# A change to a kernel

A Trainium2 kernel in Tile for eight cores. Each change is traced through the code before it is run; then its result is given, and at the end why.

## The inputs

The reference program's inputs, by name, type and shape, before any split over the cores:

~~~text
x: bfloat16 [8, 256, 48, 48]
L0_conv_W: bfloat16 [512, 256]
L0_conv_bias: bfloat16 [512]
L1_conv_norm_w: bfloat16 [2, 256]
L1_conv_norm_b: bfloat16 [2, 256]
L1_conv_in_proj_w: bfloat16 [2, 1024, 256]
L1_conv_conv_w: bfloat16 [2, 512, 4]
L1_conv_conv_b: bfloat16 [2, 512]
L1_conv_x_proj_w: bfloat16 [2, 48, 512]
L1_conv_dt_proj_w: bfloat16 [2, 512, 16]
L1_conv_dt_proj_b: bfloat16 [2, 512]
L1_conv_A_log: bfloat16 [2, 512, 16]
L1_conv_D_param: bfloat16 [2, 512]
L1_conv_out_proj_w: bfloat16 [2, 256, 512]
~~~

## The kernel

This version passes the check below.

~~~python
from concourse import mybir
import concourse.bass as bass
F32 = mybir.dt.float32
BF16 = mybir.dt.bfloat16
F16 = mybir.dt.float16
ACT = mybir.ActivationFunctionType
ALU = mybir.AluOpType
L = 2304
NB = 18
C = 256
DI = 512
NS = 16
CHUNKS = [(0, 384), (384, 896), (896, 1408), (1408, 1920), (1920, 2304)]
SG = 4
def input_shard_spec():
    return {"x": (("core_a", "core_b", "hbm"), None, None, None)}
def kernel(tc, ins, outs):
    nc = tc.nc
    with tc.sbuf_pool(name="const", bufs=1) as const, tc.tile_pool(
        name="dram", bufs=1, space=bass.MemoryType.DRAM
    ) as dram:
        with tc.block(schedule_with_timeline_sim=True):
            _body(tc, nc, ins, outs, const, dram)
def _body(tc, nc, ins, outs, const, dram):
    V, S, G, T = nc.vector, nc.scalar, nc.gpsimd, nc.tensor
    ident = const.tile([128, 128], BF16, name="ident")
    ident16 = const.tile([128, 128], F16, name="ident16")
    for t in (ident, ident16):
        G.memset(t[:], 1.0)
        G.affine_select(out=t[:], in_=t[:], pattern=[[-1, 128]], compare_op=ALU.is_equal,
                        fill=0.0, base=0, channel_multiplier=1)
    cen = const.tile([128, 2, 256], BF16, name="cen")
    G.memset(cen[:], -1.0 / 256)
    for a in range(2):
        G.affine_select(out=cen[:, a, a * 128:a * 128 + 128], in_=cen[:, a, a * 128:a * 128 + 128],
                        pattern=[[-1, 128]], compare_op=ALU.not_equal, fill=255.0 / 256, base=0,
                        channel_multiplier=1)
    gmat = const.tile([128, 128], F32, name="gmat")
    G.memset(gmat[:], 0.125)
    gv = gmat[:].rearrange("p (g j) -> p g j", j=8)
    G.affine_select(out=gv, in_=gv, pattern=[[-8, 16], [0, 8]], compare_op=ALU.is_ge,
                    fill=0.0, base=0, channel_multiplier=1)
    G.affine_select(out=gv, in_=gv, pattern=[[8, 16], [0, 8]], compare_op=ALU.is_ge,
                    fill=0.0, base=7, channel_multiplier=-1)
    ones = const.tile([1, 128], BF16, name="ones")
    V.memset(ones[:], 1.0)
    onec = const.tile([128, 1], BF16, name="onec")
    V.memset(onec[:], 1.0)
    onef = const.tile([128, 1], F32, name="onef")
    V.memset(onef[:], 1.0)
    onesq = const.tile([128, 128], BF16, name="onesq")
    V.memset(onesq[:], 1.0)
    eps5 = const.tile([128, 1], F32, name="eps5")
    V.memset(eps5[:], 1e-5)
    warm = const.tile([128, 1], F32, name="warm")
    S.activation(out=warm[:], in_=eps5[:], func=ACT.Ln)
    tid = const.tile([1, NB], F32, name="tid")
    for nt in range(NB):
        V.memset(tid[:, nt:nt + 1], 32.0 + nt)
    m102 = const.tile([1, 1], F32, name="m102")
    V.memset(m102[:], -1.02)
    mone = const.tile([128, 1], F32, name="mone")
    V.memset(mone[:], -1.0)
    mhalf = const.tile([128, 8], F32, name="mhalf")
    V.memset(mhalf[:], -0.5)
    x1 = const.tile([128, 2, L], F32, name="x1")
    bst1 = const.tile([128, 2, 9, 6], F32, name="bst1")
    gsc = const.tile([128, 2, 2, 2], F32, name="gsc")
    def gn_coeffs(bst, stage, wk, pp):
        mv = wk.tile([128, 2, 3], F32, name="mv", tag="mv")
        for a in range(2):
            V.bn_aggr(out=mv[:, a, 0:2], in_=bst[:, a, :, :].rearrange("p n s -> p (n s)"))
        V.tensor_tensor(out=mv[:, :, 2], in0=mv[:, :, 0], in1=mv[:, :, 0], op=ALU.mult)
        pg = pp.tile([128, 6], F32, name="pg", tag="tr", bufs=2)
        T.matmul(out=pg[:], lhsT=gmat[:], rhs=mv[:].rearrange("p a s -> p (a s)"), start=True, stop=True)
        gm = wk.tile([128, 2, 3], F32, name="gm", tag="gm")
        V.tensor_copy(out=gm[:].rearrange("p a s -> p (a s)"), in_=pg[:])
        var = wk.tile([128, 2, 2], F32, name="var", tag="var")
        V.scalar_tensor_tensor(out=var[:, :, 0], in0=gm[:, :, 1], scalar=1e-5, in1=gm[:, :, 2], op0=ALU.add, op1=ALU.add)
        V.tensor_tensor(out=var[:, :, 1], in0=gm[:, :, 0], in1=gm[:, :, 0], op=ALU.mult)
        V.tensor_tensor(out=var[:, :, 0], in0=var[:, :, 0], in1=var[:, :, 1], op=ALU.subtract)
        G.tensor_tensor(out=gsc[:, stage, :, 0], in0=var[:, :, 0], in1=mhalf[:, 0:2], op=ALU.pow)
        V.scalar_tensor_tensor(out=gsc[:, stage, :, 1], in0=gm[:, :, 0], scalar=-1.0, in1=gsc[:, stage, :, 0],
                               op0=ALU.mult, op1=ALU.mult)
    dds = [dram.tile([4, 128 * 2049], BF16, name=f"dd{q}") for q in range(2)]
    Wt = []
    with tc.sbuf_pool(name="s0", bufs=1) as p0, tc.psum_pool(name="ps0", bufs=1) as pp0:
        x_sb = p0.tile([128, 2, L], BF16, name="x_sb")
        xin = ins["x"][0].rearrange("c h w -> c (h w)").rearrange("(a p) t -> p a t", p=128)
        for a in range(2):
            (nc.sync if a == 0 else nc.scalar).dma_start(out=x_sb[:, a, :], in_=xin[:, a, :])
        wn = p0.tile([128, 4, 256], BF16, name="wn")
        nc.sync.dma_start(out=wn[:], in_=ins["L0_conv_W"].rearrange("(a p) c -> p a c", p=128))
        wb = p0.tile([1, 512], BF16, name="wb")
        nc.sync.dma_start(out=wb[:], in_=ins["L0_conv_bias"].rearrange("(a f) -> a f", a=1))
        bpb = p0.tile([128, 2], BF16, name="bpb")
        nc.scalar.dma_start(out=bpb[:], in_=ins["L0_conv_bias"][256:512].rearrange("(a p) -> p a", p=128))
        bp = p0.tile([128, 2], F32, name="bp")
        G.tensor_copy(out=bp[:], in_=bpb[:])
        wT = p0.tile([128, 2, 512], BF16, name="wT")
        for h in range(2):
            pt = pp0.tile([128, 512], BF16, name="pt", tag="tr", bufs=2)
            for a in range(4):
                T.transpose(out=pt[:, a * 128:(a + 1) * 128], in_=wn[:, a, h * 128:(h + 1) * 128], identity=ident[:])
            V.tensor_copy(out=wT[:, h, :], in_=pt[:])
        bst0 = p0.tile([128, 2, 6, 6], F32, name="bst0")
        for a in range(2):
            for j in range(6):
                V.bn_stats(out=bst0[:, a, j, :], in_=x_sb[:, a, j * 384:(j + 1) * 384])
        gn_coeffs(bst0, 0, p0, pp0)
        xg = p0.tile([128, 2, L], F16, name="xg")
        for a in range(2):
            V.tensor_scalar(out=xg[:, a, :], in0=x_sb[:, a, :], scalar1=gsc[:, 0, a, 0:1],
                            scalar2=gsc[:, 0, a, 1:2], op0=ALU.mult, op1=ALU.add)
        feat = p0.tile([128, NB, 256], BF16, name="feat")
        phT = p0.tile([128, 2, L], F16, name="phT")
        CH = [(j * 512, min(512, L - j * 512)) for j in range(5)]
        pos = x1
        rn = p0.tile([128, L], F32, name="rn", tag="E", bufs=3)
        for t0, w in CH:
            sq = p0.tile([128, 2, 512], BF16, name="sq", tag="sq", bufs=2)
            for a in range(2):
                pf = pp0.tile([128, 512], F32, name="pf", tag="S", bufs=5)
                for h in range(2):
                    T.matmul(out=pf[:, :w], lhsT=wT[:, h, 256 + a * 128:384 + a * 128], rhs=xg[:, h, t0:t0 + w],
                             start=(h == 0), stop=(h == 1))
                S.activation(out=sq[:, a, :w], in_=pf[:, :w], func=ACT.Square, bias=bp[:, a:a + 1])
                V.tensor_scalar(out=pos[:, a, t0:t0 + w], in0=pf[:, :w], scalar1=bp[:, a:a + 1], scalar2=None,
                                op0=ALU.add)
            pq = pp0.tile([128, 512], F32, name="pq", tag="tr", bufs=2)
            for a in range(2):
                T.matmul(out=pq[:, :w], lhsT=onesq[:], rhs=sq[:, a, :w], start=(a == 0), stop=(a == 1))
            V.tensor_scalar(out=rn[:, t0:t0 + w], in0=pq[:, :w], scalar1=1e-24, scalar2=None, op0=ALU.max)
        S.activation(out=rn[:], in_=rn[:], func=ACT.Ln)
        for t0, w in CH:
            S.activation(out=rn[:, t0:t0 + w], in_=rn[:, t0:t0 + w], func=ACT.Exp, scale=-0.5)
            for a in range(2):
                V.tensor_tensor(out=phT[:, a, t0:t0 + w], in0=pos[:, a, t0:t0 + w], in1=rn[:, t0:t0 + w], op=ALU.mult)
        late0 = p0.tile([128, 1], F32, name="late0")
        V.tensor_scalar(out=late0[:], in0=rn[:, 0:1], scalar1=0.0, scalar2=None, op0=ALU.mult)
        def features():
            for b2 in range(NB // 2):
                pf = pp0.tile([128, 2, 256], F32, name="pff", tag="tr", bufs=2)
                for b in range(2):
                    tb = b2 * 2 + b
                    for h in range(2):
                        T.matmul(out=pf[:, b, :], lhsT=xg[:, h, tb * 128:(tb + 1) * 128], rhs=wT[:, h, 0:256],
                                 start=(h == 0), stop=False)
                    T.matmul(out=pf[:, b, :], lhsT=ones[:], rhs=wb[:, 0:256], start=False, stop=True)
                S.copy(out=feat[:, b2 * 2:b2 * 2 + 2, :], in_=pf[:])
                yield
        def weights():
          for l in range(2):
            d = {}
            wl = p0.tile([128, 8, 256], BF16, name=f"wl{l}", tag="wl")
            nc.sync.dma_start(out=wl[:], in_=ins["L1_conv_in_proj_w"][l].rearrange("(a p) c -> p a c", p=128))
            cw = p0.tile([128, 4, 4], BF16, name="cw", tag="cw")
            nc.sync.dma_start(out=cw[:], in_=ins["L1_conv_conv_w"][l].rearrange("(a p) k -> p a k", p=128))
            cwf = p0.tile([128, 4, 4], F32, name="cwf", tag="cwf")
            G.tensor_copy(out=cwf[:], in_=cw[:])
            d["wc"] = const.tile([128, 2, 4, 512], BF16, name=f"wc{l}")
            d["wz"] = const.tile([128, 2, 512], BF16, name=f"wz{l}")
            for k in range(4):
                wk_ = p0.tile([128, 4, 256], BF16, name="wk", tag="wk", bufs=2)
                for i in range(4):
                    G.tensor_scalar(out=wk_[:, i, :], in0=wl[:, i, :], scalar1=cwf[:, i, k:k + 1], scalar2=1.0,
                                    op0=ALU.mult, op1=ALU.mult)
                for h in range(2):
                    pt = pp0.tile([128, 512], BF16, name="pt", tag="tr", bufs=2)
                    for i in range(4):
                        T.transpose(out=pt[:, i * 128:(i + 1) * 128], in_=wk_[:, i, h * 128:(h + 1) * 128],
                                    identity=ident[:])
                    S.copy(out=d["wc"][:, h, k, :], in_=pt[:])
                    yield
            for h in range(2):
                pt = pp0.tile([128, 512], BF16, name="pt", tag="tr", bufs=2)
                for i in range(4):
                    T.transpose(out=pt[:, i * 128:(i + 1) * 128], in_=wl[:, 4 + i, h * 128:(h + 1) * 128],
                                identity=ident[:])
                S.copy(out=d["wz"][:, h, :], in_=pt[:])
                yield
            ow = p0.tile([128, 2, 512], BF16, name="ow", tag="ow")
            nc.sync.dma_start(out=ow[:], in_=ins["L1_conv_out_proj_w"][l].rearrange("(a p) d -> p a d", p=128))
            d["ow"] = const.tile([128, 4, 256], BF16, name=f"owT{l}")
            for a in range(2):
                pt = pp0.tile([128, 512], F32, name="pt", tag="tr", bufs=2)
                for i in range(4):
                    src = [(a, ident[:])] if l else [(e, cen[:, e, a * 128:(a + 1) * 128]) for e in range(2)]
                    for k, (e, m) in enumerate(src):
                        T.matmul(out=pt[:, i * 128:(i + 1) * 128], lhsT=ow[:, e, i * 128:(i + 1) * 128], rhs=m,
                                 start=(k == 0), stop=(k == len(src) - 1))
                S.copy(out=d["ow"][:, :, a * 128:(a + 1) * 128], in_=pt[:].rearrange("p (i c) -> p i c", i=4))
                yield
            xp = p0.tile([48, 512], BF16, name="xp", tag="xp")
            nc.sync.dma_start(out=xp[:], in_=ins["L1_conv_x_proj_w"][l])
            d["xp"] = const.tile([128, 4, 48], BF16, name=f"xpT{l}")
            pt = pp0.tile([128, 4, 48], BF16, name="pt", tag="tr", bufs=2)
            for i in range(4):
                T.transpose(out=pt[:, i, :], in_=xp[:, i * 128:(i + 1) * 128], identity=ident[:48, :48])
            S.copy(out=d["xp"][:], in_=pt[:])
            yield
            dtn = p0.tile([128, 4, 16], BF16, name="dtn", tag="dtn")
            nc.sync.dma_start(out=dtn[:], in_=ins["L1_conv_dt_proj_w"][l].rearrange("(a p) r -> p a r", p=128))
            d["dtw"] = const.tile([16, 512], BF16, name=f"dtT{l}")
            pt = pp0.tile([16, 512], BF16, name="pt", tag="tr", bufs=2)
            for i in range(4):
                T.transpose(out=pt[:, i * 128:(i + 1) * 128], in_=dtn[:, i, :], identity=ident[:])
            S.copy(out=d["dtw"][:], in_=pt[:])
            yield
            al = p0.tile([128, 4, 16], BF16, name="al", tag="al")
            nc.sync.dma_start(out=al[:], in_=ins["L1_conv_A_log"][l].rearrange("(a p) s -> p a s", p=128))
            d["A"] = const.tile([128, 4, 16], F32, name=f"A{l}")
            S.activation(out=d["A"][:], in_=al[:], func=ACT.Exp, bias=late0[:])
            G.tensor_scalar(out=d["A"][:], in0=d["A"][:], scalar1=-1.0, scalar2=None, op0=ALU.mult)
            vec = p0.tile([128, 16], BF16, name="vec", tag="vec")
            for j, (nm, n) in enumerate((("conv_b", 4), ("dt_proj_b", 4), ("D_param", 4), ("norm_w", 2), ("norm_b", 2))):
                off = [0, 4, 8, 12, 14][j]
                nc.sync.dma_start(out=vec[:, off:off + n],
                                  in_=ins["L1_conv_" + nm][l].rearrange("(a p) -> p a", p=128))
            d["vec"] = const.tile([128, 16], F32, name=f"vec{l}")
            G.tensor_copy(out=d["vec"][:], in_=vec[:])
            d["dD"] = const.tile([128, 4, 128], BF16, name=f"dD{l}")
            for i in range(4):
                G.tensor_scalar(out=d["dD"][:, i, :], in0=ident[:], scalar1=d["vec"][:, 8 + i:9 + i], scalar2=1.0,
                                op0=ALU.mult, op1=ALU.mult)
            d["xn"] = const.tile([128, 2, L + 3], BF16, name=f"xn{l}")
            G.memset(d["xn"][:, :, 0:3], 0.0)
            d["hl"] = const.tile([128, 4, 16], F32, name=f"hl{l}")
            Wt.append(d)
            yield
        NG = 2
        W = NG * 128
        fl = p0.tile([1, NB], F32, name="fl")
        PTs = {}
        live = {}
        def av(ng, part=None):
            PT = PTs[ng]
            lo, hi = (0, W) if part is None else (part * 128, part * 128 + 128)
            n0 = ng * W + lo
            w = hi - lo
            po = pp0.tile([128, 2, W], F32, name="po", tag="av", bufs=1)
            for a in range(2):
                for mb in range(NB):
                    T.matmul(out=po[:, a, :w], lhsT=feat[:, mb, a * 128:(a + 1) * 128], rhs=PT[:, mb, lo:hi],
                             start=(mb == 0), stop=(mb == NB - 1))
            V.tensor_tensor(out=x1[:, :, n0:n0 + w], in0=po[:, :, :w], in1=x_sb[:, :, n0:n0 + w], op=ALU.add)
            if part != 0:
                for a in range(2):
                    V.bn_stats(out=bst1[:, a, ng, :], in_=x1[:, a, ng * W:(ng + 1) * W])
        def sums(ng):
            PT = PTs[ng]
            pt1 = pp0.tile([1, W], F32, name="pt1", tag="tr", bufs=2)
            for mb in range(NB):
                T.matmul(out=pt1[:], lhsT=onec[:], rhs=PT[:, mb, :], start=(mb == 0), stop=(mb == NB - 1))
            jk = p0.tile([1, W], F32, name="jk", tag="jk", bufs=2)
            for b in range(NG):
                sl = slice(b * 128, b * 128 + 128)
                S.activation(out=jk[:, sl], in_=pt1[:, sl], func=ACT.Relu, bias=m102[:],
                             accum_out=fl[:, ng * NG + b:ng * NG + b + 1])
        def to_PT(nt, P, rs, into=None):
            ng, b = divmod(nt, NG)
            if into is None and b == 0:
                PTs[ng] = p0.tile([128, NB, W], BF16, name="PT", tag="PT", bufs=3)
            rs_ = p0.tile([128, 1], F32, name="rs_", tag="rs_", bufs=2)
            G.tensor_tensor(out=rs_[:], in0=rs, in1=mone[:], op=ALU.pow)
            dg = p0.tile([128, 128], BF16, name="dg", tag="dg", bufs=2)
            G.tensor_scalar(out=dg[:], in0=ident[:], scalar1=rs_[:], scalar2=1.0, op0=ALU.mult, op1=ALU.mult)
            for mg in range(5):
                k = min(4, NB - mg * 4)
                pt = pp0.tile([128, 512], F32, name="ptm", tag="tr", bufs=2)
                for q in range(k):
                    mb = mg * 4 + q
                    T.matmul(out=pt[:, q * 128:(q + 1) * 128], lhsT=P[:, mb * 128:(mb + 1) * 128],
                             rhs=dg[:], start=True, stop=True)
                ev = V.tensor_copy if nt >= NB - 1 and mg % 2 else S.copy
                PT, c0 = into or (PTs[ng], b * 128)
                ev(out=PT[:, mg * 4:mg * 4 + k, c0:c0 + 128],
                   in_=pt[:, :k * 128].rearrange("p (q n) -> p q n", q=k))
        def sim(nt, j, tok=None):
            tok = slice(nt * 128, (nt + 1) * 128) if tok is None else tok
            w = min(512, L - j * 512)
            ps = pp0.tile([128, 512], F32, name="ps", tag="S", bufs=5)
            for h in range(2):
                T.matmul(out=ps[:, :w], lhsT=phT[:, h, tok],
                         rhs=phT[:, h, j * 512:j * 512 + w], start=(h == 0), stop=(h == 1))
            return ps, w
        def softmax16(m16):
            nb_ = p0.tile([128, 1], F32, name="nb", tag="nb", bufs=3)
            e16 = p0.tile([128, 16], F32, name="e16", tag="e16", bufs=3)
            sm = p0.tile([128, 1], F32, name="sm", tag="sm", bufs=3)
            V.tensor_scalar(out=nb_[:], in0=m16[:, 0:1], scalar1=-1.0, scalar2=None, op0=ALU.mult)
            S.activation(out=e16[:], in_=m16[:], func=ACT.Exp, bias=nb_[:], accum_out=sm[:])
            return nb_, e16, sm
        def front(nt):
            cand = p0.tile([128, NB, 8], F32, name="cand", tag="cand", bufs=2)
            cf = cand[:].rearrange("p c e -> p (c e)")
            banks = []
            for j in range(5):
                ps, w = sim(nt, j)
                banks.append((ps, w))
                nc_ = w // 128
                pv = ps[:, :w].rearrange("p (k c) -> p c k", c=nc_)
                for c in range(nc_):
                    V.max(out=cand[:, j * 4 + c, :], in_=pv[:, c, :])
            m16 = p0.tile([128, 16], F32, name="m16", tag="m16", bufs=3)
            V.max(out=m16[:, 0:8], in_=cf)
            c2 = p0.tile([128, NB * 8], F32, name="c2", tag="c2", bufs=1)
            V.match_replace(out=c2[:], in_to_replace=m16[:, 0:8], in_values=cf, imm_value=-1e30)
            V.max(out=m16[:, 8:16], in_=c2[:])
            nb_, e16, sm = softmax16(m16)
            E = p0.tile([128, L], F32, name="E", tag="E", bufs=3)
            for j, (ps, w) in enumerate(banks):
                S.activation(out=E[:, j * 512:j * 512 + w], in_=ps[:, :w], func=ACT.Exp, bias=nb_[:])
            live[nt] = (E, e16, sm)
        def back(nt):
            E, e16, sm = live.pop(nt)
            P = p0.tile([128, L], BF16, name="P", tag="P", bufs=2)
            if nt < NB - 2:
                M = p0.tile([128, L], BF16, name="M", tag="M", bufs=2)
                V.tensor_scalar(out=M[:], in0=E[:], scalar1=e16[:, 15:16], scalar2=None, op0=ALU.is_ge)
                G.tensor_tensor(out=P[:], in0=E[:], in1=M[:], op=ALU.mult)
            else:
                ac = p0.tile([128, 5], F32, name="ac", tag="ac", bufs=2)
                for j in range(5):
                    sl = slice(j * 512, min(L, j * 512 + 512))
                    V.scalar_tensor_tensor(out=P[:, sl], in0=E[:, sl], scalar=e16[:, 15:16], in1=E[:, sl],
                                           op0=ALU.is_ge, op1=ALU.mult, accum_out=ac[:, j:j + 1])
            to_PT(nt, P, sm[:])
            if nt >= NB - 2:
                r1 = p0.tile([128, 1], F32, name="r1", tag="r1", bufs=2)
                V.tensor_reduce(out=r1[:], in_=ac[:], axis=mybir.AxisListType.X, op=ALU.add)
                V.scalar_tensor_tensor(out=r1[:], in0=sm[:], scalar=-1.02, in1=r1[:], op0=ALU.mult, op1=ALU.add)
                V.tensor_scalar(out=flt[:, nt - NB + 2:nt - NB + 3], in0=r1[:], scalar1=0.0, scalar2=None, op0=ALU.max)
        zero = p0.tile([128, 2049], BF16, name="zero", tag="sq", bufs=2)
        G.memset(zero[:], 0.0)
        for q in range(2):
            for b in range(4):
                nc.sync.dma_start(out=dds[q][b, :].rearrange("(k x) -> k x", x=2049), in_=zero[:])
        wgen = weights()
        fgen = features()
        flt = p0.tile([128, 2], F32, name="flt")
        for nt in range(NB):
            front(nt)
            for _ in range(5 if nt else 1):
                next(fgen, None)
            if nt == NB - 1:
                av(NB // NG - 2)
                sums(NB // NG - 2)
            if nt >= 1:
                back(nt - 1)
            if nt >= 3 and (nt - 3) % NG == NG - 1:
                av((nt - 3) // NG)
                sums((nt - 3) // NG)
            if nt >= 2:
                for _ in range(2):
                    next(wgen, None)
        for _ in wgen:
            pass
        av(NB // NG - 1, 0)
        back(NB - 1)
        av(NB // NG - 1, 1)
        pz = pp0.tile([1, 2], F32, name="pz", tag="tr", bufs=2)
        T.matmul(out=pz[:], lhsT=onef[:], rhs=flt[:], start=True, stop=True)
        V.tensor_copy(out=fl[:, NB - 2:NB], in_=pz[:])
        V.tensor_scalar(out=fl[:], in0=fl[:], scalar1=0.0, scalar2=None, op0=ALU.is_gt)
        V.tensor_tensor(out=fl[:], in0=fl[:], in1=tid[:], op=ALU.mult)
        flm = p0.tile([1, 1], F32, name="flm")
        V.tensor_reduce(out=flm[:], in_=fl[:], axis=mybir.AxisListType.X, op=ALU.add)
        fli = p0.tile([1, 1], mybir.dt.int32, name="fli")
        V.tensor_copy(out=fli[:], in_=flm[:])
        flag = nc.values_load(fli[:], min_val=0, max_val=NB * 32 + NB * NB)
        def exact(tile_id):
            tok = bass.ds(tile_id * 128, 128)
            PT = p0.tile([128, NB, W], BF16, name="PT", tag="PT", bufs=3)
            Ss = p0.tile([128, L], F32, name="Ss", tag="E", bufs=3)
            cand = p0.tile([128, 5, 8], F32, name="cand5", tag="cand", bufs=2)
            for j in range(5):
                ps, w = sim(0, j, tok)
                V.max(out=cand[:, j, :], in_=ps[:, :w])
                S.copy(out=Ss[:, j * 512:j * 512 + w], in_=ps[:, :w])
            m16 = p0.tile([128, 16], F32, name="m16", tag="m16", bufs=3)
            V.max(out=m16[:, 0:8], in_=cand[:].rearrange("p c e -> p (c e)"))
            S2 = p0.tile([128, L], F32, name="S2", tag="E", bufs=3)
            V.match_replace(out=S2[:], in_to_replace=m16[:, 0:8], in_values=Ss[:], imm_value=-1e30)
            V.max(out=m16[:, 8:16], in_=S2[:])
            nb_, e16, sm = softmax16(m16)
            E = p0.tile([128, L], BF16, name="Eb", tag="M", bufs=2)
            S.activation(out=E[:], in_=Ss[:], func=ACT.Exp, bias=nb_[:])
            V.match_replace(out=S2[:], in_to_replace=m16[:, 8:16], in_values=S2[:], imm_value=-1e30)
            P = p0.tile([128, L], BF16, name="P", tag="P", bufs=2)
            for j in range(5):
                sl = slice(j * 512, min(L, j * 512 + 512))
                V.scalar_tensor_tensor(out=P[:, sl], in0=S2[:, sl], scalar=-1e29, in1=E[:, sl],
                                       op0=ALU.is_le, op1=ALU.mult)
            to_PT(0, P, sm[:], (PT, 0))
            po = pp0.tile([128, 2, W], F32, name="po", tag="av", bufs=1)
            for a in range(2):
                for mb in range(NB):
                    T.matmul(out=po[:, a, :128], lhsT=feat[:, mb, a * 128:(a + 1) * 128],
                             rhs=PT[:, mb, 0:128], start=(mb == 0), stop=(mb == NB - 1))
            V.tensor_tensor(out=x1[:, :, tok], in0=po[:, :, :128], in1=x_sb[:, :, tok], op=ALU.add)
            ng = tile_id // NG
            for a in range(2):
                V.bn_stats(out=bst1[:, a, bass.ds(ng, 1), :], in_=x1[:, a, bass.ds(ng * W, W)])
        with tc.If(flag != 0):
            with tc.If(flag < 64) as one:
                exact(nc.s_assert_within(
                    flag - 32, 0, NB - 1,
                    skip_runtime_bounds_check_because="32 <= flag < 32 + NB when one tile is flagged"))
            with one.Else():
                with tc.For_i(0, NB, 1) as each:
                    exact(each)
        gn_coeffs(bst1, 1, p0, pp0)
    with tc.sbuf_pool(name="s1", bufs=1) as p1, tc.psum_pool(name="ps1", bufs=1) as pp1:
        ygs = {}
        fr = {}
        def frontend(l, ci):
            d = Wt[l]
            t0, t1 = CHUNKS[ci]
            n = t1 - t0
            nb = n // 128
            first = l == 0 and ci == 0
            f = fr[(l, ci)] = dict(n=n, nb=nb, Cb=[], dB=[])
            rstd = p1.tile([128, 4, 2], F32, name="rstd", tag="rstd", bufs=2)
            jk2 = p1.tile([128, 256], BF16, name="jk2", tag="jk2", bufs=1)
            xnT = p1.tile([128, 4, 256], BF16, name="xnT", tag="xnT", bufs=1)
            if l == 0:
                xg1 = p1.tile([128, 2, 512], BF16, name="xg1", tag="xg1", bufs=1)
                for a in range(2):
                    S.activation(out=xg1[:, a, :n], in_=x1[:, a, t0:t1], func=ACT.Identity,
                                 scale=gsc[:, 1, a, 0:1], bias=gsc[:, 1, a, 1:2])
            srcs = []
            for b in range(nb):
                if b % 2 == 0:
                    src2 = pp1.tile([128, 2, 256], F32, name="src", tag="misc", bufs=2)
                src = src2[:, b % 2, :]
                srcs.append(src)
                if l == 0:
                    for a in range(2):
                        T.matmul(out=src, lhsT=xg1[:, a, b * 128:(b + 1) * 128], rhs=cen[:, a, :],
                                 start=(a == 0), stop=(a == 1))
                else:
                    yg = ygs[(0, ci)]
                    for i in range(4):
                        T.matmul(out=src, lhsT=yg[:, i, b * 128:(b + 1) * 128], rhs=Wt[0]["ow"][:, i, :],
                                 start=(i == 0), stop=(i == 3))
            yield
            for b in range(nb):
                S.activation(out=jk2[:], in_=srcs[b], func=ACT.Square, accum_out=rstd[:, b, 1:2])
            G.tensor_scalar(out=rstd[:, :nb, 1], in0=rstd[:, :nb, 1], scalar1=1.0 / 256, scalar2=1e-5,
                            op0=ALU.mult, op1=ALU.add)
            G.tensor_tensor(out=rstd[:, :nb, 0], in0=rstd[:, :nb, 1], in1=mhalf[:, 0:nb], op=ALU.pow)
            yield
            for b in range(nb):
                S.activation(out=xnT[:, b, :], in_=srcs[b], func=ACT.Copy, scale=rstd[:, b, 0:1])
            for a in range(2):
                pt = pp1.tile([128, 512], BF16, name="ptx", tag="misc", bufs=2)
                for b in range(nb):
                    T.transpose(out=pt[:, b * 128:(b + 1) * 128], in_=xnT[:, b, a * 128:(a + 1) * 128],
                                identity=ident[:])
                S.activation(out=d["xn"][:, a, 3 + t0:3 + t1], in_=pt[:, :n], func=ACT.Identity,
                             scale=d["vec"][:, 12 + a:13 + a], bias=d["vec"][:, 14 + a:15 + a])
            yield
            v = p1.tile([128, 4, 512], BF16, name="v", tag="v", bufs=1)
            xz = p1.tile([128, 8, 512], BF16, name="xz", tag="xz", bufs=2)
            xc = f["xc"] = xz[:, 0:4, :]
            zs = f["zs"] = xz[:, 4:8, :]
            for i in range(4):
                pc = pp1.tile([128, 512], F32, name="pc", tag="misc", bufs=2)
                m = 0
                for k in range(4):
                    for h in range(2):
                        T.matmul(out=pc[:, :n], lhsT=d["wc"][:, h, k, i * 128:(i + 1) * 128],
                                 rhs=d["xn"][:, h, t0 + k:t1 + k], start=(m == 0), stop=(m == 7))
                        m += 1
                if first and i % 2:
                    V.tensor_scalar(out=v[:, i, :n], in0=pc[:, :n], scalar1=d["vec"][:, i:i + 1], scalar2=None,
                                    op0=ALU.add)
                else:
                    S.activation(out=v[:, i, :n], in_=pc[:, :n], func=ACT.Identity, bias=d["vec"][:, i:i + 1])
                yield
            def zmm(i):
                pc = pp1.tile([128, 512], F32, name="pz", tag="misc", bufs=2)
                for h in range(2):
                    T.matmul(out=pc[:, :n], lhsT=d["wz"][:, h, i * 128:(i + 1) * 128],
                             rhs=d["xn"][:, h, 3 + t0:3 + t1], start=(h == 0), stop=(h == 1))
                return pc
            pz = [zmm(0), zmm(1)]
            S.activation(out=xc[:, :, :n], in_=v[:, :, :n], func=ACT.Silu)
            for i in range(4):
                S.activation(out=zs[:, i, :n], in_=pz[i][:, :n], func=ACT.Silu)
                if i < 2:
                    pz.append(zmm(i + 2))
            yield
            px = pp1.tile([48, 512], F32, name="px", tag="misc", bufs=2)
            for i in range(4):
                T.matmul(out=px[:, :n], lhsT=d["xp"][:, i, :], rhs=xc[:, i, :n], start=(i == 0), stop=(i == 3))
            xd = p1.tile([48, 512], BF16, name="xd", tag="xd", bufs=2)
            S.copy(out=xd[:, :n], in_=px[:, :n])
            cd = dram.tile([16, n], BF16, name=f"cd{l}_{ci}")
            nc.sync.dma_start(out=cd[:], in_=xd[32:48, :n])
            BT = p1.tile([128, 4, 16], BF16, name="BT", tag="BT", bufs=2)
            pb = pp1.tile([128, 4, 16], F32, name="pb", tag="misc", bufs=2)
            for b in range(nb):
                for i in range(4):
                    T.matmul(out=pb[:, b, :], lhsT=xc[:, i, b * 128:(b + 1) * 128], rhs=d["xp"][:, i, 16:32],
                             start=(i == 0), stop=(i == 3))
            S.copy(out=BT[:, :nb, :], in_=pb[:, :nb, :])
            if not first:
                dflat = dds[(ci + l) % 2]
                for b in range(nb):
                    nc.sync.dma_start(out=dflat[b, :].rearrange("(k x) -> k x", x=2049)[:, 0:2048:128], in_=BT[:, b, :])
                dd = dflat[:, 0:128 * 2048].rearrange("b (k x) -> k b x", x=2048)
            dt = f["dt"] = p1.tile([128, 4, 512], BF16, name="dt", tag="dt", bufs=2)
            for i in range(4):
                pd = pp1.tile([128, 512], F32, name="pd", tag="misc", bufs=2)
                T.matmul(out=pd[:, :n], lhsT=d["dtw"][:, i * 128:(i + 1) * 128], rhs=xd[0:16, :n],
                         start=True, stop=True)
                S.activation(out=dt[:, i, :n], in_=pd[:, :n], func=ACT.Softplus, bias=d["vec"][:, 4 + i:5 + i])
            yield
            for sg in range(NS // SG):
                cb = p1.tile([128, SG, 512], BF16, name="cb", tag="cb", bufs=5)
                nc.sync.dma_start(
                    out=cb[:, :, :n],
                    in_=cd[sg * SG:(sg + 1) * SG, :].rearrange("(o s) t -> o s t", o=1).to_broadcast([128, SG, n]))
                f["Cb"].append(cb)
                db = p1.tile([128, 4, SG, 128], BF16, name="db", tag="db", bufs=6)
                if first:
                    for b in range(nb):
                        G.affine_select(
                            out=db[:, b, :, :],
                            in_=BT[:, b, sg * SG:(sg + 1) * SG].unsqueeze(2).to_broadcast([128, SG, 128]),
                            pattern=[[0, SG], [1, 128]], compare_op=ALU.is_equal, fill=0.0, base=0,
                            channel_multiplier=-1)
                else:
                    nc.sync.dma_start(out=db[:, :nb, :, :],
                                      in_=dd[:, 0:nb, 0:2048].rearrange("k b (s t) -> k b s t", t=128)
                                      [:, :, sg * SG:(sg + 1) * SG, :])
                f["dB"].append(db)
            yield
            uT = f["uT"] = p1.tile([128, 4, 512], BF16, name="uT", tag="uT", bufs=2)
            u = p1.tile([128, 4, 512], BF16, name="u", tag="v", bufs=1)
            V.tensor_tensor(out=u[:, :, :n], in0=dt[:, :, :n], in1=xc[:, :, :n], op=ALU.mult)
            for b in range(nb):
                pt = pp1.tile([128, 512], BF16, name="ptu", tag="misc", bufs=2)
                for i in range(4):
                    T.transpose(out=pt[:, i * 128:(i + 1) * 128], in_=u[:, i, b * 128:(b + 1) * 128],
                                identity=ident[:])
                (V.tensor_copy if first else S.copy)(out=uT[:, b, :], in_=pt[:])
        def exps(l, ci, step):
            d = Wt[l]
            f = fr[(l, ci)]
            n = f["n"]
            i, sg = divmod(step, NS // SG)
            if step == 0:
                f["a"] = {}
                if ci:
                    ae = p1.tile([128, 4, 16], F32, name="ae", tag="ae", bufs=2)
                    G.tensor_tensor(out=ae[:], in0=d["A"][:], in1=f["dt"][:, :, 0:1].to_broadcast([128, 4, 16]),
                                    op=ALU.mult)
                    S.activation(out=ae[:], in_=ae[:], func=ACT.Exp)
                    f["ah"] = p1.tile([128, 4, 16], BF16, name="ah", tag="ah", bufs=2)
                    f["ae"] = ae
            if sg == 0 and ci:
                G.tensor_tensor(out=f["ah"][:, i, :], in0=f["ae"][:, i, :], in1=d["hl"][:, i, :], op=ALU.mult)
            for q in range(SG):
                s = sg * SG + q
                a_ = p1.tile([128, 512], BF16, name="a_", tag="a", bufs=10)
                S.activation(out=a_[:, :n], in_=f["dt"][:, i, :n], func=ACT.Exp, scale=d["A"][:, i, s:s + 1])
                f["a"][(i, s)] = a_
        def inputs_(l, ci, step):
            f = fr[(l, ci)]
            i, sg = divmod(step, NS // SG)
            f["b"] = []
            for q in range(SG):
                s = sg * SG + q
                b_ = pp1.tile([128, 512], F32, name="b_", tag="b", bufs=4)
                for b in range(f["nb"]):
                    T.matmul(out=b_[:, b * 128:(b + 1) * 128], lhsT=f["uT"][:, b, i * 128:(i + 1) * 128],
                             rhs=f["dB"][sg][:, b, q, :], start=True, stop=(b > 0 or ci == 0))
                    if b == 0 and ci:
                        T.matmul(out=b_[:, 0:1], lhsT=ident[:], rhs=f["ah"][:, i, s:s + 1], start=False, stop=True)
                f["b"].append(b_)
        def scan(l, ci, step):
            d = Wt[l]
            f = fr[(l, ci)]
            n = f["n"]
            i, sg = divmod(step, NS // SG)
            if step == 0:
                ygs[(l, ci)] = p1.tile([128, 4, 512], BF16, name="yg", tag="yg", bufs=2)
            h = p1.tile([128, SG, 512], BF16, name="h", tag="h", bufs=3)
            ch = f["ch"] = p1.tile([128, SG, 512], BF16, name="ch", tag="ch", bufs=2)
            for q in range(SG):
                V.tensor_tensor_scan(out=h[:, q, :n], data0=f["a"].pop((i, sg * SG + q))[:, :n],
                                     data1=f["b"][q][:, :n], initial=0.0, op0=ALU.mult, op1=ALU.add)
            if ci < len(CHUNKS) - 1:
                G.tensor_copy(out=d["hl"][:, i, sg * SG:(sg + 1) * SG], in_=h[:, :, n - 1])
            G.tensor_tensor(out=ch[:, :, :n], in0=h[:, :, :n], in1=f["Cb"][sg][:, :, :n], op=ALU.mult)
        def outs_(l, ci, step):
            d = Wt[l]
            f = fr[(l, ci)]
            n = f["n"]
            i, sg = divmod(step, NS // SG)
            if sg == 0:
                f["y"] = pp1.tile([128, 512], F32, name="y", tag="y", bufs=2)
                T.matmul(out=f["y"][:, :n], lhsT=d["dD"][:, i, :], rhs=f["xc"][:, i, :n], start=True, stop=False)
            for q in range(SG):
                T.matmul(out=f["y"][:, :n], lhsT=ident[:], rhs=f["ch"][:, q, :n], start=False,
                         stop=(sg == NS // SG - 1 and q == SG - 1))
            if sg == NS // SG - 1:
                def gate(y=f["y"]):
                    V.tensor_tensor(out=ygs[(l, ci)][:, i, :n], in0=y[:, :n], in1=f["zs"][:, i, :n], op=ALU.mult)
                return gate
        nC = len(CHUNKS)
        evs = [dram.tile([8, 128, 2 * (t1 - t0)], BF16, name=f"every{c}") for c, (t0, t1) in enumerate(CHUNKS)]
        seq = [(0, 0), (0, 1)]
        for ci in range(2, nC):
            seq += [(1, ci - 2), (0, ci)]
        seq += [(1, nC - 2), (1, nC - 1)]
        for _ in frontend(0, 0):
            pass
        with tc.collective(replica_groups=[list(range(8))], shared_outs=[e[:] for e in evs], sems=nC) as cc:
            def project(ci):
                t0, t1 = CHUNKS[ci]
                n = t1 - t0
                pos_ = []
                for a in range(2):
                    po = pp1.tile([128, 512], F32, name="pof", tag="misc", bufs=2)
                    for i in range(4):
                        T.matmul(out=po[:, :n], lhsT=Wt[1]["ow"][:, i, a * 128:(a + 1) * 128],
                                 rhs=ygs[(1, ci)][:, i, :n], start=(i == 0), stop=(i == 3))
                    pos_.append(po)
                return pos_
            def finish(ci, pos_):
                t0, t1 = CHUNKS[ci]
                n = t1 - t0
                fin = p1.tile([128, 2 * n], BF16, name=f"fin{ci}", tag="fin", bufs=2)
                for a in range(2):
                    V.tensor_tensor(out=fin[:, a * n:(a + 1) * n], in0=pos_[a][:, :n], in1=x1[:, a, t0:t1], op=ALU.add)
                inc = cc.remote_dma_broadcast_einops(evs[ci][:], fin[:], remote_sem=cc.sems[ci],
                                                     repeat="R p f -> S R p f")
                cc.wait_inc(cc.sems[ci], inc, acquire=[evs[ci][:]])
                for r in range(8):
                    o = outs[0][r].rearrange("c h w -> c (h w)").rearrange("(a p) t -> p a t", p=128)
                    nc.sync.dma_start(out=o[:, :, t0:t1], in_=evs[ci][r].rearrange("p (a t) -> p a t", a=2))
            steps = [(l, ci, st) for l, ci in seq for st in range(16)]
            exps(*steps[0])
            inputs_(*steps[0])
            exps(*steps[1])
            due = {}
            nG = len(steps)
            gen = None
            with tc.manual_schedule(engines={mybir.EngineType.DVE, mybir.EngineType.Activation}):
                for g in range(nG + 4):
                    live_ = g < nG
                    if live_:
                        l, ci, st = steps[g]
                        scan(l, ci, st)
                    for fn in due.pop(g, ()):
                        fn()
                    if g + 1 < nG:
                        inputs_(*steps[g + 1])
                    if g + 2 < nG:
                        exps(*steps[g + 2])
                    if live_:
                        gate = outs_(l, ci, st)
                        if gate:
                            gd = g + 2 if g + 1 < nG else g + 1
                            due.setdefault(gd, []).append(gate)
                            if st == 15 and l == 1:
                                def fin_(ci=ci, gd=gd):
                                    p = project(ci)
                                    due.setdefault(gd + 1, []).append(lambda: finish(ci, p))
                                due[gd].append(fin_)
                        if st == 2 - 1:
                            k = g // 16
                            gen = frontend(*seq[k + 1]) if k + 1 < len(seq) else iter(())
                        if st >= 2:
                            next(gen, None)
                        if st == 13:
                            for _ in gen:
                                pass
~~~

## The check

Each version is built for the chip and then run in the instruction-level simulator with its race detector on. The run must end, and the outputs must be finite and agree with the reference within bounds. A version can fail by a data race, a semaphore race, a deadlock, NaN or inf, wrong values, a read of memory that it has not written, or a refusal by the build. The simulator fills memory that was never written with NaN and refuses most reads of bytes that still belong to an earlier tile. Tile gives a tile its slot at its first write; tiles of one tag take their slots in the order in which the code first writes them, while other ready work may be reordered; a deadlock over slots is found when the kernel is built.

## Change 1, to the kernel above

~~~diff
--- before.py
+++ after.py
@@ -538,6 +538,7 @@
                                       [:, :, sg * SG:(sg + 1) * SG, :])
                 f["dB"].append(db)
             yield
+            yield
             uT = f["uT"] = p1.tile([128, 4, 512], BF16, name="uT", tag="uT", bufs=2)
             u = p1.tile([128, 4, 512], BF16, name="u", tag="v", bufs=1)
             V.tensor_tensor(out=u[:, :, :n], in0=dt[:, :, :n], in1=xc[:, :, :n], op=ALU.mult)
@@ -587,7 +588,7 @@
             n = f["n"]
             i, sg = divmod(step, NS // SG)
             if step == 0:
-                ygs[(l, ci)] = p1.tile([128, 4, 512], BF16, name="yg", tag="yg", bufs=2)
+                ygs[(l, ci)] = p1.tile([128, 4, 512], BF16, name="yg", tag="yg", bufs=3)
             h = p1.tile([128, SG, 512], BF16, name="h", tag="h", bufs=3)
             ch = f["ch"] = p1.tile([128, SG, 512], BF16, name="ch", tag="ch", bufs=2)
             for q in range(SG):
@@ -610,7 +611,11 @@
             if sg == NS // SG - 1:
                 def gate(y=f["y"]):
                     V.tensor_tensor(out=ygs[(l, ci)][:, i, :n], in0=y[:, :n], in1=f["zs"][:, i, :n], op=ALU.mult)
-                return gate
+                def evac(y=f["y"]):
+                    ye = p1.tile([128, 512], BF16, name="ye", tag="ye", bufs=2)
+                    S.copy(out=ye[:, :n], in_=y[:, :n])
+                    return lambda: gate(ye)
+                return gate, evac
         nC = len(CHUNKS)
         evs = [dram.tile([8, 128, 2 * (t1 - t0)], BF16, name=f"every{c}") for c, (t0, t1) in enumerate(CHUNKS)]
         seq = [(0, 0), (0, 1)]
@@ -648,6 +653,9 @@
             inputs_(*steps[0])
             exps(*steps[1])
             due = {}
+            late = {}
+            def tight(k):
+                return 2 <= k < len(seq) and seq[k][0] == 1 and seq[k - 2] == (0, seq[k][1])
             nG = len(steps)
             gen = None
             with tc.manual_schedule(engines={mybir.EngineType.DVE, mybir.EngineType.Activation}):
@@ -664,19 +672,27 @@
                         exps(*steps[g + 2])
                     if live_:
                         gate = outs_(l, ci, st)
+                        k = g // 16
                         if gate:
-                            gd = g + 2 if g + 1 < nG else g + 1
-                            due.setdefault(gd, []).append(gate)
+                            gate, evac = gate
+                            if k < len(seq) - 1 and not tight(k + 2):
+                                gd = g + 4
+                                late.setdefault(g + 3, []).append((evac, gd))
+                            else:
+                                gd = g + 2 if g + 1 < nG else g + 1
+                                due.setdefault(gd, []).append(gate)
                             if st == 15 and l == 1:
                                 def fin_(ci=ci, gd=gd):
                                     p = project(ci)
                                     due.setdefault(gd + 1, []).append(lambda: finish(ci, p))
-                                due[gd].append(fin_)
-                        if st == 2 - 1:
-                            k = g // 16
+                                due.setdefault(gd, []).append(fin_)
+                        for ev, gd_ in late.pop(g, ()):
+                            due.setdefault(gd_, []).insert(0, ev())
+                        start = 2 if tight(k + 1) else 0
+                        if st == start:
                             gen = frontend(*seq[k + 1]) if k + 1 < len(seq) else iter(())
-                        if st >= 2:
+                        if st >= start:
                             next(gen, None)
-                        if st == 13:
+                        if st == 14:
                             for _ in gen:
                                 pass
~~~

### Trace

1. The diff, hunk by hunk.
- `frontend`: a second bare `yield` after the cb/db DMAs. It adds one empty stage and no buffers.
- `scan`: tag `yg` goes from 2 to 3 slots of 4096 B per partition.
- `outs_`: it returns `(gate, evac)`. `evac` allocates `ye` (SBUF, BF16 [128,512], 2 slots), copies PSUM `y` into it on ScalarE, and returns a closure that gates from `ye`.
- Driver: adds a dict `late` and a predicate `tight(k)`.
- Main loop: gates go to `due[g+2]` or through `late[g+3]` to `due[g+4]`. `fin_` moves with `gd`. The frontend starts at `st` 0 or 2, and the drain moves to `st` 14.

2. Values of `tight`. `seq` is k=0 (0,0), 1 (0,1), 2 (1,0), 3 (0,2), 4 (1,1), 5 (0,3), 6 (1,2), 7 (0,4), 8 (1,3), 9 (1,4). k=2 has `seq[0]==(0,0)`, so it is tight. k=4 has `seq[2]==(1,0)`, k=6 has `seq[4]==(1,1)` and k=8 has `seq[6]==(1,2)`, so none of these is. k=9 has `seq[7]==(0,4)`, so it is tight. Blocks 1 to 6 and 8 therefore take the late path, and blocks 0, 7 and 9 the direct one. The frontend starts at `st` 2 in blocks 1 and 8, and at 0 elsewhere.

3. Does a layer-1 frontend read `yg` before its last gate is in the program? Block 0's step 15 (g=15) gates at g=17. Frontend (1,0) first runs at g=18, and `due.pop` precedes the generator anyway. Block 7's last gate is at block 8 `st` 1, and frontend (1,4) starts at `st` 2. Block 1's last gate is at block 2 `st` 3, and frontend (1,1) starts in block 3. Blocks 3 and 5 have the same distance to blocks 5 and 7. Each read follows all four writes in code order, so Tile sees the dependency. This closes.

4. Are late entries lost or misordered? `late.pop(g)` sits under `if live_`, so it needs g<160. The last late gate is block 8 step 15, g=143: evac at 146, gate at 147. For `st` 15 with l=1, `due[gd]` first receives `fin_` at g. Then `.insert(0, ev())` at g+3 puts the gate in front, so `project` follows it. Block 9 gives gd=160 at its last step, and `finish` is at 161, within `range(nG + 4)`. No entry is dropped.

5. Closures. `gate, evac = gate` rebinds the loop's name, but `lambda: gate(ye)` looks up `gate` in the `outs_` frame, which is still the function. `i`, `n`, `f`, `l` and `ci` are per call. `y=f["y"]` is bound as a default, so the later `f["y"]` does not replace it. The copy and the gate both use `:n`, so no unwritten column is read.

6. PSUM tag `y`, two banks. Group i is opened at 4i, finished at 4i+3, and copied at the end of iteration 4i+6. Group i+2 opens at 4i+8. Across blocks the last group is copied at `st` 2, and its bank is wanted again at `st` 4. The copy waits only for `outs_` matmuls of three steps earlier, hence for earlier VectorE scans. `ye` lives from 4i+6 to 4i+7, so two slots suffice.

7. The copy operand: ScalarE reading fp32 PSUM and writing BF16 SBUF. The Trainium skill's PSUM page allows ScalarE to read PSUM; the narrow-write limit concerns PSUM destinations, and this one is in SBUF. It adds one BF16 rounding before a product already stored as BF16, a relative error of about 2^-9. That is small beside the other BF16 stages.

8. Frontend stages counted by `next`: N1 src, N2 squares, N3 xn, N4 to N7 conv, N8 z and Silu, N9 x_proj/BT/dt, N10 DMAs, N11 empty, N12 u/uT. Start 0 puts N12 at `st` 11, start 2 at `st` 13, and the drain at 14 finds nothing left. `exps` of the next block's step 0 runs at `st` 14 and needs `dt`, written at N9 (`st` 8 or 10). `inputs_` for step 0 runs at `st` 15 and needs `uT`. Both are in time.

9. Can tag `misc` (2 banks) close a cycle with `project`? In blocks 3, 5 and 7, N1 to N3 fall at `st` 0 to 2. The two `src` tiles are last read in N3, and so are the `ptx` tiles. `project` at `st` 3 takes both banks, then N4's `pc` in the same iteration needs one back. That bank frees when VectorE runs `finish` at `st` 4. So ScalarE's N4 activation, in fixed order, waits for VectorE at `st` 4.

10. Following that wait back: VectorE first runs `scan` of `st` 4. Its `a_` tiles come from `exps` in iteration `st` 2, and its inputs come from `inputs_` in `st` 3 and GpSimd's `ah`. `finish` needs `project`, which needs the gate at `st` 3, which needs `ye` copied on ScalarE at `st` 2. Every ScalarE item in the chain stands before the N4 activation. `ch` needs `outs_` of `st` 2, whose matmuls need nothing from N4. The `pc` matmul becomes ready only when its bank frees, while other TensorE work stays ready. There is a stall but no cycle. Block 9 has an empty generator, and blocks 1 and 8 follow layer-0 blocks with no `project`.

11. `xz`, two slots. The frontend run in block k first writes `xz` by Silu at N8, `st` 7 or 9. The slot's earlier tile belongs to block k-1, whose last reader is the late gate's `f["zs"]` at block k `st` 3. VectorE at `st` 3 waits on nothing from N8. `v`/`u` with one slot keep their code order: Silu releases `v` before N12 writes `u`. `dt` and `uT` replace tiles of block k-1, already finished.

12. `cb` (5) and `db` (6) now load from `st` 9. The second `cb` waits for step 12's GpSimd product, and the third `db` for `inputs_` of step 12. Do those need anything queued behind on the sync queue? They use the current block's already loaded tiles, and N12 reads only `dt` and `xc`. `finish`'s output DMAs were written at `st` 4, ahead. The `dds` rewrite at N9 is ordered by Tile against earlier reads. This closes.

13. `yg` slots. Block 3's first write at `st` 7 takes the slot of yg(0,0), last read in block 1. Block 4 takes that of (0,1), read at block 3 `st` 0. Block 5 takes that of (1,0), projected at block 3 `st` 3. All are released earlier.

14. SBUF bytes per partition. Const: 21792 for the shared tiles and 2·24544 for weights, so 70880. Pool `s1`: rstd 64, jk2 512, xnT 2048, xg1 2048, v 4096, xz 16384, xd 2048, BT 256, dt 8192, cb 20480, db 24576, uT 8192, ae 512, ah 256, a 10240, yg 12288, h 12288, ch 8192, ye 2048, fin 4096, so 138816. The total is 209696, under about 208 KiB (the Trainium skill's SBUF page) by about 3100 B. The unchanged `s0` phase adds up to about 212280 and builds, so this fits too. PSUM stays at 2+4+2 banks.

15. Weighing. The remote broadcast keeps one tile and one semaphore per chunk, and every core runs the same program; only the timing shifts. The riskiest new access is the frontend crossing `project` on `misc`, closed by `finish` at `gd + 1` depending only on earlier ScalarE work. Next is the `yg` read, closed by `not tight(k + 2)` together with `start = 2 if tight(k + 1) else 0`. No fault was found, so the forecast is a pass, with remaining doubt about a slot deadlock in the fixed-order schedule.

Verdict before the run: it passes the check (chance of passing: 86 in 100).

### Result

The version passed the check.

## Why change 1 passed

A near version read memory that it had not written, or went out of bounds:

~~~text
concourse.bass_interp.WorkerFailure: Worker process crashed during simulation: 2 (exit code 1), 3 (exit code 1), 4 (exit code 1), 6 (exit code 1), 7 (exit code 1)
Worker 2 raised RuntimeError: Attempt to read data for sbuf tensor yg_9526 (id: 1209) accessed memory that's potentially conflicting with
- yg_7683 (line 592, id: 965)
(The other workers' errors are in this exception's `raised`, and on stderr.)
~~~

From that version to this one:

~~~diff
--- before.py
+++ after.py
@@ -540,5 +540,4 @@
             yield
             yield
-            yield
             uT = f["uT"] = p1.tile([128, 4, 512], BF16, name="uT", tag="uT", bufs=2)
             u = p1.tile([128, 4, 512], BF16, name="u", tag="v", bufs=1)
@@ -590,5 +589,5 @@
             i, sg = divmod(step, NS // SG)
             if step == 0:
-                ygs[(l, ci)] = p1.tile([128, 4, 512], BF16, name="yg", tag="yg", bufs=2)
+                ygs[(l, ci)] = p1.tile([128, 4, 512], BF16, name="yg", tag="yg", bufs=3)
             h = p1.tile([128, SG, 512], BF16, name="h", tag="h", bufs=3)
             ch = f["ch"] = p1.tile([128, SG, 512], BF16, name="ch", tag="ch", bufs=2)
@@ -656,4 +655,6 @@
             due = {}
             late = {}
+            def tight(k):
+                return 2 <= k < len(seq) and seq[k][0] == 1 and seq[k - 2] == (0, seq[k][1])
             nG = len(steps)
             gen = None
@@ -675,5 +676,5 @@
                         if gate:
                             gate, evac = gate
-                            if 0 < k < len(seq) - 1:
+                            if k < len(seq) - 1 and not tight(k + 2):
                                 gd = g + 4
                                 late.setdefault(g + 3, []).append((evac, gd))
@@ -688,5 +689,5 @@
                         for ev, gd_ in late.pop(g, ()):
                             due.setdefault(gd_, []).insert(0, ev())
-                        start = 2 if k + 1 == 2 else 0
+                        start = 2 if tight(k + 1) else 0
                         if st == start:
                             gen = frontend(*seq[k + 1]) if k + 1 < len(seq) else iter(())
~~~

A layer-1 frontend must stand in the code after the four gates that fill the `ygs[(0, ci)]` it reads. The tightest places are (0,0) to (1,0) and (0,4) to (1,4), two blocks apart in `seq`; the others are three apart.

The near version delayed every block with `0 < k < len(seq) - 1`. Block 7's last gate (step 15) therefore fell at block 8 `st` 3. But `start = 2 if k + 1 == 2 else 0` let frontend (1,4) begin at block 8 `st` 0, so its `src` matmul for `i` = 3 read `yg[:, 3, ...]` before anything had written it. Tile orders accesses as the code writes them, so it had no earlier write to wait for. The message, a read of one `yg` tile that conflicts with an older `yg`, fits this. It names only the tiles: by count no other `yg` read stands before its write, so the newer is (0,4); the older is likely (0,3), two tiles earlier in a two-slot tag.

Here `tight(9)` is true, so `not tight(k + 2)` puts block 7's last gate at `st` 1, and `start = 2 if tight(k + 1) else 0` puts the read at `st` 2. By count both edits are needed: late gate with start 2 gives 3 against 2, direct gate with start 0 gives 1 against 0 (neither run). A third slot alone would not write the missing quarter (not run).

The rule comes from the code and the message.

On a chip. No chip run of this version is shown, and a pass in the simulator leaves that open.

The trace in hindsight. The forecast was right. Step 3 decides it: it sets the last gate of block 7 at block 8 `st` 1 against the read at `st` 2, after step 2 worked out `tight`. Step 15 ranks the `misc` crossing first and the `yg` read second; the near version failed at a `yg` read. The pass settles, for the checker, the remaining doubt about a slot deadlock, and that the SBUF total in step 14 fits. The recounts of steps 4, 6, 8 and 14 agree with the code (209696 B, about 3100 B left, with tiles padded to 32 B).

To carry over. When a change delays a producer's last write in a software-pipelined loop, compute the iteration of that write and of the consumer's first read for each producer and consumer pair, the closest pairs at the ends of the sequence included; extra slots do not repair a read that the code places before the write.
